# A change to a kernel

A Trainium2 kernel in raw Bass. Each change is traced through the code before it is run; then its result is given, and at the end why.

## The inputs

From the reference program:

~~~python
kernel_name = 'mk_prb_d1_jaxref_r8_47442a'
_drawn_inputs = setup_inputs
def setup_inputs(seed: int=0):
    np.random.seed(seed)
    _w = jnp.asarray
    def _L0_attn_setup():
        import jax, jax.numpy as jnp
        import numpy as np
        B, N, D_MODEL, H = (4, 256, 128, 16)
        key = jax.random.key(seed)
        k1, k2, k3 = jax.random.split(key, 3)
        x = jax.random.normal(k1, (B, N, D_MODEL), dtype=jnp.float32)
        Wqkv = jax.random.normal(k2, (3 * D_MODEL, D_MODEL), dtype=jnp.float32) * 0.02
        bqkv = jnp.zeros((3 * D_MODEL,), dtype=jnp.float32)
        Wo = jax.random.normal(k3, (D_MODEL, D_MODEL), dtype=jnp.float32) * 0.02
        bo = jnp.zeros((D_MODEL,), dtype=jnp.float32)
        return {'x': x, 'Wqkv': Wqkv, 'bqkv': bqkv, 'Wo': Wo, 'bo': bo}
    _L0_attn_in = _L0_attn_setup()
    def _L0_ffn_setup():
        import jax, jax.numpy as jnp
        import numpy as np
        B, S, E, H, NE, TOP_K = (4, 256, 128, 256, 8, 2)
        key = jax.random.key(seed)
        ks = jax.random.split(key, 5)
        s = 0.02
        return {'x': jax.random.normal(ks[0], (B, S, E), jnp.float32), 'w1': jax.random.normal(ks[1], (NE, E, H), jnp.float32) * s, 'b1': jnp.zeros((NE, H), jnp.float32), 'w2': jax.random.normal(ks[2], (NE, H, H), jnp.float32) * s, 'b2': jnp.zeros((NE, H), jnp.float32), 'w3': jax.random.normal(ks[3], (NE, H, E), jnp.float32) * s, 'b3': jnp.zeros((NE, E), jnp.float32), 'gate_w': jax.random.normal(ks[4], (E, NE), jnp.float32) * s, 'gate_b': jnp.zeros((NE,), jnp.float32)}
    _L0_ffn_in = _L0_ffn_setup()
    _d = {'L0_attn_x': _L0_attn_in['x'], 'L0_attn_Wqkv': _L0_attn_in['Wqkv'], 'L0_attn_bqkv': _L0_attn_in['bqkv'], 'L0_attn_Wo': _L0_attn_in['Wo'], 'L0_attn_bo': _L0_attn_in['bo'], 'L0_ffn_w1': _L0_ffn_in['w1'], 'L0_ffn_b1': _L0_ffn_in['b1'], 'L0_ffn_w2': _L0_ffn_in['w2'], 'L0_ffn_b2': _L0_ffn_in['b2'], 'L0_ffn_w3': _L0_ffn_in['w3'], 'L0_ffn_b3': _L0_ffn_in['b3'], 'L0_ffn_gate_w': _L0_ffn_in['gate_w'], 'L0_ffn_gate_b': _L0_ffn_in['gate_b']}
    _x0 = _d['L0_attn_x']
    _d['L0_attn_x'] = jax.random.normal(jax.random.fold_in(jax.random.key(seed), 1), (16, 512, 128), dtype=_x0.dtype)
    del _x0
    return _d
def setup_inputs(seed=0):
    import zlib
    import numpy as np
    out = dict(_drawn_inputs(seed))
    spreads = {'L0_attn_bqkv': (0.0, 0.357),
     'L0_attn_bo': (0.0, 0.1),
     'L0_ffn_b1': (0.0, 0.8),
     'L0_ffn_b2': (0.0, 0.8),
     'L0_ffn_b3': (0.0, 0.334),
     'L0_ffn_gate_b': (0.0, 0.474)}
    factors = {'L0_attn_Wqkv': 8.0,
     'L0_ffn_w1': 8.0,
     'L0_ffn_w2': 8.0,
     'L0_ffn_w3': 8.0,
     'L0_ffn_gate_w': 2.89}
    for name, (base, spread) in spreads.items():
        noise = np.random.default_rng([zlib.crc32(name.encode()), seed]).standard_normal(out[name].shape)
        drawn = base * np.exp(spread * noise) if base else spread * noise
        out[name] = jnp.asarray(drawn.astype(out[name].dtype))
    for name, factor in factors.items():
        out[name] = (out[name] * factor).astype(out[name].dtype)
    return out
~~~

## The kernel

This version passes the check below. Parts that the changes do not touch are left out, as marked.

~~~python
import concourse.bass as bass
from concourse import mybir
from contextlib import ExitStack
F32, BF16, I32, U32 = mybir.dt.float32, mybir.dt.bfloat16, mybir.dt.int32, mybir.dt.uint32
ALU, ACT, AX = mybir.AluOpType, mybir.ActivationFunctionType, mybir.AxisListType
P = 128
HEADS, HD = 16, 8
NB, SEQ, D = 16, 512, 128
CH = SEQ // P
TILES = NB * CH
NE, HID = 8, 256
SPLITS = 3
STACK = SPLITS * SPLITS * HD
SROWS = STACK + SPLITS
QUAD = 4
UNITS = HEADS // QUAD * CH
VW = 9 * HEADS + 24
SLOT = 256
ETILES = 72
WCOLS = HID + 2 * HID + 2 * D + D + 4
W2AT, W3AT, B3AT, BIAT = HID, 3 * HID, 3 * HID + 2 * D, 3 * HID + 3 * D
MOE0, MOE1, PER = 4, 10, 12
WBUFS, XBUFS = 4, 3
# ... lines 24 to 27 left out
def build_block_kernel(nc, x, wq, wk, wv, wo, bq, bk, bv, bo, gate_w, gate_b, wall, ident, tri, iota, prio, out):
    with ExitStack() as ctx:
        def sb(name, shape, dt=F32):
            return ctx.enter_context(nc.sbuf_tensor(name, shape, dt))
        def sem(name):
            return ctx.enter_context(nc.semaphore(name))
        xn = sb("xn", [P, TILES, D])
# ... lines 35 to 39 left out
        prio_s, iota_s = sb("prio_s", [P, NE]), sb("iota_s", [P, ETILES])
        stats, small = sb("stats", [P, TILES, 6]), sb("small", [P, 6, TILES])
        gate1, gate2 = sb("gate1", [P, TILES]), sb("gate2", [P, TILES])
        slots = sb("slots", [P, 2, TILES], U32)
        etile = sb("etile", [P, ETILES], U32)
        xq_rows = sb("xq_rows", [P, CH, D])
        xqT, xvT = sb("xqT", [P, SEQ]), sb("xvT", [P, SEQ])
        qk_f, qk_r = sb("qk_f", [P, 2, SEQ]), sb("qk_r", [P, SEQ])
        parts = sb("parts", [P, 2, SPLITS, SEQ], BF16)
        qstack = [sb(f"qstack{i}", [P, HEADS, SEQ], BF16) for i in range(2)]
# ... lines 50 to 61 stand in the diff
        xT = [sb(f"xT{i}", [P, SLOT]) for i in range(2)]
        h1, h2 = sb("h1", [P, 2, SLOT]), sb("h2", [P, 2, SLOT])
# ... lines 64 to 68 left out
                                 .rearrange("p (s i t) -> p s i t", s=2, i=SPLITS) for g in range(2)]
        first_xT = [xqT, xvT, xqT]
# ... lines 71 to 76 stand in the diff
        tri_b, ones_b = flat(xs[1])[:, 0:64].bitcast(BF16), flat(xs[1])[:, 64:128].bitcast(BF16)
        tri_f = flat(xs[2])[:, 0:P]
        v3 = lambda a: a.rearrange("p (t e) -> p t e", e=NE)
        tok = lambda a: a[:, :, None].to_broadcast([P, TILES, NE])
        per_e = lambda a: a[:, None, :].to_broadcast([P, TILES, NE])
        col = [flat(ys[k // 4])[:, k % 4 * TILES:(k % 4 + 1) * TILES] for k in range(8)]
        logit, shifted, ex, w_gate = wide[0:4]
        picks, rank = wide[4:6], wide[6]
# ... lines 85 to 87 left out
        psS = ctx.enter_context(nc.psum_tensor("psS", [P, 4, 512], F32))
        psM = ctx.enter_context(nc.psum_tensor("psM", [P, 2, 512], F32))
        psV = ctx.enter_context(nc.psum_tensor("psV", [P, 512], F32))
# ... lines 91 to 93 left out
        stack_d = nc.dram_tensor("stack_rows", [2, 2, HEADS, STACK, SEQ], BF16, kind="Internal").ap()
# ... lines 95 to 102 left out
        LN_GROUPS = 4
        s_const, s_zero, s_cst, s_zset = sem("s_const"), sem("s_zero"), sem("s_cst"), sem("s_zset")
        s_gpad = sem("s_gpad")
        s_ones = sem("s_ones")
        ROWS = 16 * 2 * SPLITS
        CLEAR = 8 * P
        CONSTANTS = 16 * 14
# ... lines 110 to 116 stand in the diff
        s_gdve, s_gpool = sem("s_gdve"), sem("s_gpool")
        s_etile = sem("s_etile")
        s_base = sem("s_base")
        s_pick, s_rank, s_ranked, s_slots = sem("s_pick"), sem("s_rank"), sem("s_ranked"), sem("s_slots")
        s_xqrow, s_xqt, s_xq = sem("s_xqrow"), sem("s_xqt"), sem("s_xq")
        s_keep, s_xvT = sem("s_keep"), sem("s_xvT")
        s_qp, s_kp, s_qf, s_kf = sem("s_qp"), sem("s_kp"), sem("s_qf"), sem("s_kf")
        s_part, s_rows = sem("s_part"), sem("s_rows")
        s_stack = [[sem(f"s_stack{i}{q}") for q in range(HEADS // QUAD)] for i in range(2)]
        s_vp, s_v = sem("s_vp"), sem("s_v")
        s_mxmm, s_mx, s_mp = sem("s_mxmm"), sem("s_mx"), sem("s_mp")
        s_mt, s_mT, s_mw, s_mrow = sem("s_mt"), sem("s_mT"), sem("s_mw"), sem("s_mrow")
        s_st, s_exp, s_pvu, s_ot = sem("s_st"), sem("s_exp"), sem("s_pvu"), sem("s_ot")
# ... lines 130 to 136 stand in the diff
        s_xt, s_xT, s_h1m, s_h1 = sem("s_xt"), sem("s_xT"), sem("s_h1m"), sem("s_h1")
        s_h2m, s_h2, s_ym, s_y = sem("s_h2m"), sem("s_h2"), sem("s_ym"), sem("s_y")
        s_gath = [sem(f"s_gath{i}") for i in range(2)]
        s_out = [sem(f"s_out{i}") for i in range(2)]
        AHEAD = 1
# ... lines 142 to 156 stand in the diff
            aux = aux[6:]
            for t in range(PER):
# ... lines 159 to 167 left out
        def turned_out(c, moe):
            return (psV[:, :], psM[:, 1, :], psM[:, 0, :], psX[:, :])[c] if moe else psS[:, c, :]
        def settle(eng):
            eng.sem_inc(s_settled, 1)
        def has_qk(b):
# ... lines 173 to 187 stand in the diff
            return max(UNITS * MOE1 + PACE * g + 7, UNITS * (g + 1) + 1)
# ... lines 189 to 198 stand in the diff
                body(b, b // 2, b % 2, MOE0 <= b < MOE1)
        block = ctx.enter_context(nc.Block())
        @block.sync
        def _(sp):
            for dst, src in ((xn[:, 0:2 * CH, :].rearrange("p (b c) d -> p b (c d)", c=CH), x_v[0:2]),
                             (xn[:, 2 * CH:4 * CH, :].rearrange("p (b c) d -> p b (c d)", c=CH), x_v[2:4])):
                sp.dma_start(dst, src.rearrange("b p k -> p b k")).then_inc(s_x[0], 16)
# ... lines 206 to 215 left out
            def clear(first, last):
                for r in range(first * CLEAR, last * CLEAR, CLEAR):
                    sp.dma_start(xs_d[r:r + CLEAR, :].rearrange("(p r) d -> p (r d)", p=P)
                                 .rearrange("p (i k) -> p i k", i=2),
                                 zeros[:, None, :].to_broadcast([P, 2, SEQ])).then_inc(s_zero, 16)
# ... lines 221 to 249 left out
            def expert_of(n):
                return sp.value_load(etile[0:1, bass.ds(n, 1)], min_val=0, max_val=NE - 1)
            def load_weights(e, t):
                sp.dma_start(w_e[t % WBUFS][:, :], wall[bass.ds(e, 1)].rearrange("e p n -> (e p) n")) \
                    .then_inc(s_w[t % WBUFS], 16)
# ... lines 255 to 262 stand in the diff
                write_rows(g, g // 2, g % 2, first_parts[g])
                if g < 2:
                    sp.wait_ge(s_rows, ROWS * (g + 1))
# ... lines 266 to 278 stand in the diff
                    sp.wait_ge(s_vp, b + 1)
                    settle(sp)
                    sp.wait_ge(s_keep, 16 * min(b + 2, NB - 1))
                    settle(sp)
                    sp.dma_start(xvT[:, :], xt_d[bass.ds(b + 1, 1)].rearrange("b p t -> (b p) t")).then_inc(s_xvT, 16)
                sp.wait_ge(s_res, AHEAD + b)
                sp.dma_start(xres[:, :, :].rearrange("p c d -> p (c d)"),
                             x_v[bass.ds(b, 1)].rearrange("b p k -> (b p) k")).then_inc(s_xres, 16)
# ... lines 287 to 339 left out
        def _(pool):
            def split(g, qk_f=qk_f, parts=parts, first=False):
                if not first:
                    pool.wait_ge(s_rows, ROWS * g)
                for side, s_f in ((0, s_qf), (1, s_kf)):
                    pool.wait_ge(s_f, g + 1)
                    settle(pool)
                    f, part = qk_f[:, side, :], [parts[:, side, i, :] for i in range(SPLITS)]
# ... lines 348 to 350 left out
                    pool.tensor_tensor(qk_r[:, :], f, part[0], ALU.subtract).then_inc(s_part, 1)
                    pool.wait_ge(s_part, at + 2)
                    settle(pool)
                    pool.tensor_scalar(part[1], qk_r[:, :], 1.0, 0.0, ALU.mult, ALU.add).then_inc(s_part, 1)
                    pool.wait_ge(s_part, at + 3)
                    pool.tensor_tensor(part[2], qk_r[:, :], part[1], ALU.subtract).then_inc(s_part, 1)
                    pool.wait_ge(s_part, at + 4)
            done = [0]
            def link(ins):
# ... lines 360 to 389 stand in the diff
                    link(pool.tensor_tensor(b_[:, n * NE:], a[:, n * NE:], a[:, :-n * NE], ALU.add))
# ... lines 391 to 397 stand in the diff
                    over_experts(col[4 + k], v3(tmp))
                    ins = pool.tensor_scalar(slots[:, k, :], col[4 + k], 1.0, 0.0, ALU.mult, ALU.add)
                    if k == 0:
                        link(ins)
                ins.then_inc(s_slots, 1)
            def paced(unit):
                pool.wait_ge(s_exp, 2 * unit)
            def scatter(t):
# ... lines 406 to 412 stand in the diff
                t = CH * g + c
                for k in range(2):
                    pool.indirect_dma_start(
                        out=gathered[g % 2][:, CH * k + c, :], out_offset=None, in_=ys_d,
                        in_offset=bass.IndirectOffsetOnAxis(ap=slots[:, k, t:t + 1], axis=0)) \
                        .then_inc(s_gath[g % 2], 16)
            def combine(g):
# ... lines 420 to 423 left out
                whole = outbuf[g % 2]
                for k in range(2):
                    rows = gathered[g % 2][:, CH * k:CH * (k + 1), :]
                    for c in range(CH):
                        t = CH * g + c
                        pool.tensor_scalar(rows[:, c, :], rows[:, c, :], (gate1, gate2)[k][:, t:t + 1], 0.0,
# ... lines 430 to 436 stand in the diff
            def add_bias(b):
                pool.wait_ge(s_xres, 16 * (b + 1))
                pool.tensor_tensor(xres[:, :, :], xres[:, :, :], bo_s[:, None, :].to_broadcast([P, CH, D]),
                                   ALU.add).then_inc(s_xb, 1)
            pool.memset(zeros, 0.0).then_inc(s_zset, 1)
            pool.wait_ge(s_zset, 1)
            pool.memset(v_s[0][:, :, :], 1.0).then_inc(s_ones, 1)
# ... lines 444 to 462 stand in the diff
                for u in range(UNITS if not moe else 0):
                    now = UNITS * b + u
                    for t in range(TILES):
                        if scatter_unit(t) == now:
                            paced(now)
# ... lines 468 to 476 left out
                    if u == UNITS // 2:
                        add_bias(b)
                if moe:
# ... lines 480 to 485 stand in the diff
        @block.scalar
        def _(act):
            def deviation(i):
# ... lines 489 to 496 stand in the diff
                    act.wait_ge(s_xqt, b + 4)
                    act.wait_ge(s_keep, 16 * (b + 2))
                    act.activation(xqT[:, :], psX[:, :], ACT.Copy).then_inc(s_xq, 1)
                elif kind == "q_proj":
                    act.wait_ge(s_qp, b + 4)
                    act.wait_ge(s_part, 8 * (b + 3))
                    act.activation(qk_f[:, 0, :], psM[:, 1, :], ACT.Identity, bias=bq_s[:, 0:1]).then_inc(s_qf, 1)
# ... lines 504 to 518 left out
            def gate_out(i):
# ... lines 520 to 522 left out
                act.activation(gate_T[i % 2], psV[:, :], ACT.Copy).then_inc(s_lt, 1)
            deviation(0)
            for g in range(3):
# ... lines 526 to 528 left out
                act.activation(first_xT[g][:, :], psS[:, g, :], ACT.Copy).then_inc(s_xq, 1)
                act.wait_ge(s_qp, g + 1)
# ... lines 531 to 539 stand in the diff
                act.activation(gate_xT[g % 4], psS[:, g % 3, :], ACT.Copy).then_inc(s_gx, 1)
                if g % 4 == 0 and g:
                    gate_out(g // 4 - 1)
# ... lines 543 to 551 stand in the diff
                for u in range(UNITS):
                    for half in range(2):
                        act.wait_ge(s_st, 2 * UNITS * b + 2 * u + half + 1)
                        if u >= CH and half == 0:
                            act.wait_ge(s_pvu, UNITS * b + u - CH + 1)
                        act.activation(probs[:, u % CH, 2 * half:2 * half + 2, :],
                                       psS[:, 2 * half:2 * half + 2, :], ACT.Exp, scale=SCALE).then_inc(s_exp, 1)
# ... lines 559 to 566 left out
        def _(pe):
# ... lines 568 to 594 left out
            def step(kind, t, b, par, moe=False):
# ... lines 596 to 601 left out
                elif kind == "max_turn":
                    pe.wait_ge(s_mp, 4 * (b + 2))
                    settle(pe)
# ... lines 605 to 612 stand in the diff
                    pe.matmul(psX[:, :], wk_s[:, :], xqT[:, :], start=True, stop=True).then_inc(s_kp, 1)
                elif kind == "v_proj":
                    pe.wait_ge(s_xvT, 16 * (b + 1))
                    pe.wait_ge(s_mx, 4 * HEADS * (b + 2))
                    for c in range(CH):
                        mm = pe.matmul(psM[:, 0, c * P:(c + 1) * P], xvT[:, c * P:(c + 1) * P], wv_s[:, :],
                                       start=True, stop=True)
                    mm.then_inc(s_vp, 1)
# ... lines 621 to 639 left out
                else:
# ... lines 641 to 658 left out
                    elif kind == "mid":
# ... lines 660 to 662 left out
                        for c in range(2):
                            for k in range(2):
                                at = W2AT + k * HID + c * P
                                mm = pe.matmul(psS[:, 1, c * SLOT:(c + 1) * SLOT], w[:, at:at + P], h1[:, k, :],
                                               start=(k == 0), stop=(k == 1))
                        mm.then_inc(s_h2m, 1)
                    elif kind == "down":
# ... lines 670 to 672 left out
                        for c in range(2):
                            for k in range(2):
                                at = W3AT + k * D
                                mm = pe.matmul(psS[:, 3, c * P:(c + 1) * P], h2[:, k, c * P:(c + 1) * P],
                                               w[:, at:at + D], start=(k == 0), stop=(k == 1))
# ... lines 678 to 684 stand in the diff
                pe.wait_ge(s_xq, g + 1)
                if g:
                    pe.wait_ge(s_qf, g)
                pe.matmul(psM[:, 1, :], wq_s[:, :], first_xT[g][:, :], start=True, stop=True).then_inc(s_qp, 1)
# ... lines 689 to 691 left out
                if g == 0:
                    for c in range(CH):
                        mm = pe.matmul(psM[:, 0, c * P:(c + 1) * P], xqT[:, c * P:(c + 1) * P], wv_s[:, :],
                                       start=True, stop=True)
                    mm.then_inc(s_vp, 1)
# ... lines 697 to 703 stand in the diff
                if 0 < g <= NB and g % 4 == 0:
                    pe.wait_ge(s_gx, g)
                    if g > 4:
                        pe.wait_ge(s_lt, g // 4 - 1)
                    for j in range(4):
                        mm = pe.matmul(psV[32 * j:32 * (j + 1), :], gw_s[:, :], gate_xT[j], start=True, stop=True,
                                       tile_position=(0, 32 * j))
                    mm.then_inc(s_logit, 1)
                if 4 < g <= NB + 1 and g % 4 == 1:
                    four = g // 4 - 1
# ... lines 714 to 716 left out
                    for c in range(CH):
                        mm = pe.transpose(psS[:, 3, c * P:(c + 1) * P], gate_T[four % 2][:, c * P:(c + 1) * P],
                                          ident_s[:, :])
                    mm.then_inc(s_ltt, 1)
# ... lines 721 to 723 left out
            for g in range(GATES_FIRST):
                gate(g)
            for h in range(HEADS):
                gate(GATES_FIRST + h)
                max_tiles(0, 0, 0, CH * h, CH * (h + 1))
# ... lines 729 to 740 stand in the diff
                tiles = [min(4 * HEADS, 4 * HEADS * u // MAX_UNITS) for u in range(UNITS + 1)]
                for u in range(UNITS):
# ... lines 743 to 771 left out
        def _(dve):
            done = [0]
            def link(ins):
                done[0] += 1
                ins.then_inc(s_dve, 1)
                dve.wait_ge(s_dve, done[0])
# ... lines 778 to 781 left out
            def statistics(i):
                t0, t1 = TILES // LN_GROUPS * i, TILES // LN_GROUPS * (i + 1)
                dve.wait_ge(s_x[i], 16 * 2)
                for t in range(t0, t1):
                    ins = dve.bn_stats(stats[:, t, :], xn[:, t, :])
                link(ins)
                st = stats[:, t0:t1, :]
                mean, tmp, var, sq = (small[:, k, t0:t1] for k in (0, 1, 2, 5))
                dve.tensor_tensor(sq, st[:, :, 1], st[:, :, 4], ALU.subtract)
                dve.tensor_tensor(tmp, st[:, :, 2], st[:, :, 5], ALU.add)
                link(dve.tensor_tensor(mean, st[:, :, 1], st[:, :, 4], ALU.add))
                dve.tensor_scalar(mean, mean, 0.5, None, ALU.mult)
                link(dve.tensor_tensor(sq, sq, sq, ALU.mult))
# ... lines 795 to 808 stand in the diff
                    dve.reduce_max(mx[:, c, h:h + 1], max_banks[(CH * h + c) % 3], AX.X).then_inc(s_mx, 1)
            def split_max(g):
                part = [mparts[:, :, HEADS * i:HEADS * (i + 1)] for i in range(SPLITS)]
                dve.wait_ge(s_mx, 4 * HEADS * (g + 1))
                dve.tensor_scalar(part[0], mx[:, :, :], -1.0, None, ALU.mult).then_inc(s_mp, 1)
                dve.wait_ge(s_mp, 4 * g + 1)
                dve.scalar_tensor_tensor(out=mr[:, :, :], in0=mx[:, :, :], scalar=-1.0, in1=part[0], op0=ALU.mult,
                                         op1=ALU.subtract).then_inc(s_mp, 1)
# ... lines 817 to 820 left out
            def step(kind, t, b, par, moe=False):
# ... lines 822 to 832 left out
                elif kind in ("out0", "out1", "out2", "out3"):
                    c = int(kind[3])
                    src = turned_out(c, moe).rearrange("p (h e) -> p h e", e=32)
                    dve.wait_ge(s_outt, CH * b + c + 1)
                    dve.reciprocal(rden[:, c, :], src[:, :, HD]).then_inc(s_rd, 1)
                    dve.wait_ge(s_rd, CH * b + c + 1)
                    dve.tensor_tensor(att[:, c, :].rearrange("p (h e) -> p h e", e=HD), src[:, :, 0:HD],
                                      rden[:, c, :, None].to_broadcast([P, HEADS, HD]), ALU.mult).then_inc(s_norm, 1)
# ... lines 841 to 849 stand in the diff
                    dve.wait_ge(s_xt, n + 1)
                    dve.tensor_copy(xT[t % 2][:, :], psS[:, 2, 0:SLOT]).then_inc(s_xT, 1)
                elif kind == "down":
                    n = PER * (b - MOE0) + t
                    dve.wait_ge(s_ym, n + 1)
                    dve.wait_ge(s_yst[t % XBUFS], 16 * AHEAD + 16 * (PER // XBUFS * (b - MOE0) + t // XBUFS))
# ... lines 856 to 867 stand in the diff
                    dst = logit[:, NE * CH * (4 * i + j):NE * CH * (4 * i + j + 1)].rearrange("p (c e) -> p c e", e=NE)
# ... lines 869 to 892 stand in the diff
                count = counts[:, 0:NE]
                link(dve.tensor_reduce(count, wide[1].rearrange("p (t e) -> p e t", e=NE), AX.X, ALU.add))
                link(dve.tensor_scalar(ints, count, float(SLOT - 1), None, ALU.add))
                link(dve.tensor_single_scalar(ints, ints, SLOT.bit_length() - 1, ALU.logical_shift_right))
                link(dve.tensor_copy(counts[:, 0:NE], ints))
                link(dve.tensor_copy(counts[:, NE:2 * NE], ints))
                p, r, n = NE, 2 * NE, 1
                while n < NE:
                    dve.tensor_copy(counts[:, r:r + n], counts[:, p:p + n])
                    link(dve.tensor_tensor(counts[:, r + n:r + NE], counts[:, p + n:p + NE], counts[:, p:p + NE - n],
                                           ALU.add))
                    p, r, n = r, (r % (3 * NE)) + NE, 2 * n
                link(dve.tensor_copy(end, counts[:, p:p + NE]))
                link(dve.tensor_tensor(base, end, counts[:, 0:NE], ALU.subtract))
                dve.tensor_scalar(base, base, float(SLOT), None, ALU.mult).then_inc(s_base, 1)
                c = stats[:, :, :].rearrange("p t k -> p (t k)")
                for t0 in range(0, ETILES, ETILES // 2):
                    n = ETILES // 2
                    marks = v3(c[:, 0:n * NE])
                    link(dve.tensor_tensor(marks, iota_s[:, t0:t0 + n, None].to_broadcast([P, n, NE]),
                                           end[:, None, :].to_broadcast([P, n, NE]), ALU.is_ge))
                    link(dve.tensor_reduce(c[:, n * NE:n * NE + n], marks, AX.X, ALU.add))
                    ins = dve.tensor_scalar(etile[:, t0:t0 + n], c[:, n * NE:n * NE + n], float(NE - 1), None, ALU.min)
                    if t0 == 0:
                        link(ins)
# ... lines 918 to 923 stand in the diff
            dve.tensor_copy(tri_b, tri_f)
# ... lines 925 to 950 stand in the diff
                if has_next(b):
# ... lines 952 to 957 stand in the diff
    import concourse.bacc as bacc
# ... lines 959 to 961 left out
    rows = get("L0_attn_Wqkv").reshape(HEADS, 3, HD, D)
    bias = get("L0_attn_bqkv").reshape(HEADS, 3, HD)
# ... lines 964 to 971 left out
        b2.reshape(NE, 2, P).transpose(0, 2, 1)], axis=2)
# ... lines 973 to 988 left out
~~~

## The check

Each version is built for the chip and then run in the instruction-level simulator with its race detector on. The run must end, and the outputs must be finite and agree with the reference within bounds. A version can fail by a data race, a semaphore race, a deadlock, NaN or inf, wrong values, a read of memory that it has not written, or a refusal by the build. The simulator fills memory that was never written with NaN and refuses most reads of bytes that still belong to an earlier tile. The race detector takes semaphore waits and drains, with what follows from them, as order. Queue order serves between TensorE's matmuls and transposes, except in the row-tile case below; on another engine it does not order a compute instruction's write after an earlier compute instruction's read, whatever the distance. It also counts as data races, when nothing orders them, two engines on one PSUM bank and 32-partition quadrant, reads included; two matmuls from different row tiles of one tiling mode into one bank and quadrant; and two Pool instructions in which different Q7 cores both read or both write the same 16 partitions, the cores being counted from each operand's start partition. A wait on an engine's compute instruction covers its earlier compute instructions. Most reads of SBUF or PSUM bytes last written under another tensor's name are refused, padding included.

## Change 1, to the kernel above

~~~diff
--- before.py
+++ after.py
@@ -50,12 +50,13 @@
         kstack = [sb(f"kstack{i}", [P, HEADS, SEQ], BF16) for i in range(2)]
         v_s = [sb(f"v_s{i}", [P, CH, VW]) for i in range(2)]
         probs = sb("probs", [P, CH, QUAD, SEQ])
-        mx, mr = sb("mx", [P, CH, HEADS]), sb("mr", [P, CH, HEADS])
+        mx = sb("mx", [P, CH, HEADS])
         mparts = sb("mparts", [P, CH, SPLITS * HEADS], BF16)
         mT = sb("mT", [SPLITS * HEADS, SEQ], BF16)
         ot = sb("ot", [P, HEADS // QUAD, SEQ])
         rden, att = sb("rden", [P, CH, HEADS]), sb("att", [P, CH, D])
         attT, xres = sb("attT", [P, SEQ]), sb("xres", [P, CH, D])
+        res0 = sb("res0", [P, CH, D])
         w_e = [sb(f"w_e{i}", [P, WCOLS]) for i in range(WBUFS)]
         xs = [sb(f"xs{i}", [P, 2, D]) for i in range(XBUFS)]
         ys = [sb(f"ys{i}", [P, 2, D]) for i in range(XBUFS)]
@@ -71,6 +72,7 @@
         gate_xT = [blocks(10 + i, 1) for i in range(4)]
         gate_T = [blocks(14 + i, 1) for i in range(2)]
         flat = lambda a: a[:, :, :].rearrange("p c d -> p (c d)")
+        mr = small[:, 0, :].rearrange("p (c h) -> p c h", c=CH)
         wide = [w_e[i][:, k * SEQ:(k + 1) * SEQ] for i in range(3) for k in range(2)] + [flat(h2)]
         zeros = flat(h1)
         pair_b = flat(xs[0]).bitcast(BF16)
@@ -110,7 +112,9 @@
         s_x = [sem(f"s_x{i}") for i in range(LN_GROUPS)]
         s_dve, s_pool = sem("s_dve"), sem("s_pool")
         s_var, s_sd = sem("s_var"), sem("s_sd")
-        s_xn = sem("s_xn")
+        s_centred = sem("s_centred")
+        s_xn = [sem(f"s_xn{i}") for i in range(LN_GROUPS)]
+        s_rstd = sem("s_rstd")
         s_gxt, s_gx, s_logit = sem("s_gxt"), sem("s_gx"), sem("s_logit")
         s_lt, s_ltt, s_lread = sem("s_lt"), sem("s_ltt"), sem("s_lread")
         s_gshift, s_gexp, s_gsum = sem("s_gshift"), sem("s_gexp"), sem("s_gsum")
@@ -130,7 +134,7 @@
         s_outt, s_rd, s_norm = sem("s_outt"), sem("s_rd"), sem("s_norm")
         s_att, s_attT, s_wo = sem("s_att"), sem("s_attT"), sem("s_wo")
         s_xres, s_xb, s_res = sem("s_xres"), sem("s_xb"), sem("s_res")
-        s_scat = [sem(f"s_scat{i}") for i in range(4)]
+        s_scat = [sem(f"s_scat{g}") for g in range(NB)]
         s_w = [sem(f"s_w{i}") for i in range(WBUFS)]
         s_xs = [sem(f"s_xs{i}") for i in range(XBUFS)]
         s_yst = [sem(f"s_yst{i}") for i in range(XBUFS)]
@@ -142,15 +146,15 @@
         s_half, s_comb = sem("s_half"), sem("s_comb")
         s_weigh = sem("s_weigh")
         s_settled = sem("s_settled")
-        GATES_FIRST = 11
+        GATES_FIRST = 4
         MAX_UNITS = 15
-        AUX = ["max_turn", "pv_last", "xq_turn", "out0", "out1", "out2", "out3", "q_proj", "v_proj",
+        AUX = ["max_turn", "rank", "pv_last", "xq_turn", "out0", "out1", "out2", "out3", "q_proj", "v_proj",
                "att_turn", "k_proj", "wo"]
         AUX_MOE = ["max_turn", "v_proj", "pv_last", "xq_turn", "q_proj", "k_proj",
                    "out0", "out1", "out2", "out3", "att_turn", "wo"]
         def between(b, moe):
             if not moe:
-                return [(a, None) for a in AUX if (has_qk(b) or a not in ("xq_turn", "q_proj", "k_proj"))
+                return [(a, None) for a in AUX if (a != "rank" or b == 0) and (has_qk(b) or a not in ("xq_turn", "q_proj", "k_proj"))
                         and (has_next(b) or a not in ("max_turn", "v_proj"))]
             aux = [(a, None) for a in AUX_MOE]
             steps = aux[0:3] + [("slot_turn", 0), aux[3], ("slot_turn", 1), ("up", 0)] + aux[4:6]
@@ -173,15 +177,12 @@
             return b + 3 < NB
         def has_next(b):
             return b + 1 < NB
-        SEGMENTS = (0, 4, 8, 12, NB)
-        def segment(g):
-            return sum(g >= first for first in SEGMENTS[1:-1])
         def scattered_all(eng):
-            for i in range(len(SEGMENTS) - 1):
-                eng.wait_ge(s_scat[i], 2 * 16 * CH * (SEGMENTS[i + 1] - SEGMENTS[i]))
+            for g in range(NB):
+                eng.wait_ge(s_scat[g], 2 * 16 * CH)
         PACE = 5
         def scatter_unit(t):
-            return 3 + t * 12 // 16 if t < UNITS else UNITS - 1 + (t - UNITS) * 47 // 48
+            return 20 + t * 42 // TILES
         def gather_unit(g):
             return UNITS * MOE1 + PACE * g
         def combine_unit(g):
@@ -189,10 +190,9 @@
         def steps_of(b, u):
             now = UNITS * b + u
             return [(g, 2 * (now - combine_unit(g))) for g in range(NB - 1)
-                    if isinstance(b, int) and 0 <= now - combine_unit(g) < CH]
+                    if 0 <= now - combine_unit(g) < CH]
         def stored(b, q):
-            return [g for g in range(NB) if isinstance(b, int) and b < NB
-                    and max(0, -(-(combine_unit(g) + CH - UNITS * b) // CH)) == q
+            return [g for g in range(NB) if max(0, -(-(combine_unit(g) + CH - UNITS * b) // CH)) == q
                     and combine_unit(g) + CH > UNITS * b - CH * (q == 0)]
         def batches(body):
             for b in range(NB):
@@ -255,8 +255,6 @@
             def load_rows(n, t):
                 sp.dma_start(xs[t % XBUFS][:, :, :].rearrange("p c d -> p (c d)"),
                              xs_v[bass.ds(n, 1)].rearrange("n p k -> (n p) k")).then_inc(s_xs[t % XBUFS], 16)
-            sp.wait_ge(s_zset, 1)
-            clear(0, 6)
             for g in range(3):
                 if g:
                     keep_rows(g, first_xT[g])
@@ -266,13 +264,15 @@
                     sp.wait_ge(s_ones, 2 * (g + 1))
                     for q in range(HEADS // QUAD):
                         read_rows(g, q)
-                clear((6, 8, 10)[g], (8, 10, 18)[g])
+            sp.wait_ge(s_zset, 1)
+            clear(0, 18)
             write_max(0, 0)
             read_max(0, 0)
             def body(b, i, par, moe):
                 if has_qk(b):
                     if not moe:
-                        sp.wait_ge(s_xn, LN_GROUPS)
+                        for i in range(LN_GROUPS):
+                            sp.wait_ge(s_xn[i], 1)
                     sp.wait_ge(s_xqt, b + 3)
                     sp.dma_start(xq_rows[:, :, :], xn[:, bass.ds(CH * (b + 3), CH), :]).then_inc(s_xqrow, 16)
                 if has_next(b):
@@ -360,30 +360,37 @@
                 done[0] += 1
                 ins.then_inc(s_pool, 1)
                 pool.wait_ge(s_pool, done[0])
-            def over_experts(dst, src, last=link):
+            def over_experts(dst, src, op=ALU.add, last=link):
                 four = flat(ys[2])[:, 0:4 * TILES].rearrange("p (t e) -> p t e", e=4)
                 two = flat(xs[2])[:, P:P + 2 * TILES].rearrange("p (t e) -> p t e", e=2)
-                link(pool.tensor_tensor(four, src[:, :, 0:4], src[:, :, 4:8], ALU.add))
-                link(pool.tensor_tensor(two, four[:, :, 0:2], four[:, :, 2:4], ALU.add))
-                last(pool.tensor_tensor(dst[:, :, None], two[:, :, 0:1], two[:, :, 1:2], ALU.add))
+                link(pool.tensor_tensor(four, src[:, :, 0:4], src[:, :, 4:8], op))
+                link(pool.tensor_tensor(two, four[:, :, 0:2], four[:, :, 2:4], op))
+                last(pool.tensor_tensor(dst[:, :, None], two[:, :, 0:1], two[:, :, 1:2], op))
             def route():
-                w, tmp = w_gate, wide[1]
-                pool.wait_ge(s_gdve, 1)
+                w = w_gate
+                pool.wait_ge(s_lread, NB // 4)
+                over_experts(col[0], v3(logit), ALU.max)
                 pool.tensor_tensor(v3(shifted), v3(logit), tok(col[0]), ALU.subtract).then_inc(s_gshift, 1)
                 pool.wait_ge(s_gexp, 1)
-                over_experts(col[1], v3(ex), lambda ins: ins.then_inc(s_gsum, 1))
-                pool.wait_ge(s_gdve, 2)
-                pool.tensor_tensor(v3(w), v3(ex), tok(col[2]), ALU.mult).then_inc(s_gpool, 1)
+                over_experts(col[1], v3(ex), ALU.add, lambda ins: ins.then_inc(s_gsum, 1))
+                pool.wait_ge(s_gdve, 1)
+                link(pool.tensor_tensor(v3(w), v3(ex), tok(col[2]), ALU.mult))
                 for k in range(2):
-                    pool.wait_ge(s_gdve, 3 + 2 * k)
-                    pool.tensor_tensor(v3(rank), v3(rank), per_e(prio_s[:, :]), ALU.mult).then_inc(s_gpool, 1)
-                    pool.wait_ge(s_gdve, 4 + 2 * k)
+                    gate = (gate1, gate2)[k]
+                    over_experts(gate[:, :], v3(w), ALU.max)
+                    link(pool.tensor_tensor(v3(rank), v3(w), tok(gate[:, :]), ALU.is_equal))
+                    link(pool.tensor_tensor(v3(rank), v3(rank), per_e(prio_s[:, :]), ALU.mult))
+                    over_experts(col[3], v3(rank), ALU.max)
+                    link(pool.tensor_tensor(v3(picks[k]), v3(rank), tok(col[3]), ALU.is_equal))
                     if k == 0:
                         link(pool.tensor_tensor(w, w, picks[0], ALU.subtract))
-                        pool.tensor_tensor(w, w, picks[0], ALU.subtract).then_inc(s_gpool, 1)
+                        link(pool.tensor_tensor(w, w, picks[0], ALU.subtract))
                 pool.tensor_tensor(pair_b, picks[0], picks[1], ALU.add).then_inc(s_pick, 1)
+            def place():
+                tmp = wide[1]
                 in_tile, total = wide[0:2]
                 pool.wait_ge(s_ranked, 3)
+                pool.wait_ge(s_base, 1)
                 a, b_, n = wide[2], wide[3], 1
                 while n < TILES:
                     link(pool.tensor_scalar(b_[:, 0:n * NE], a[:, 0:n * NE], 1.0, 0.0, ALU.mult, ALU.add))
@@ -391,7 +398,6 @@
                     a, b_, n = b_, a, 2 * n
                 link(pool.tensor_tensor(rank, a, total, ALU.subtract))
                 link(pool.tensor_tensor(rank, rank, in_tile, ALU.add))
-                pool.wait_ge(s_base, 1)
                 link(pool.tensor_tensor(v3(rank), v3(rank), per_e(base), ALU.add))
                 for k in range(2):
                     link(pool.tensor_tensor(tmp, picks[k], rank, ALU.mult))
@@ -406,7 +412,7 @@
                 for k in range(2):
                     pool.indirect_dma_start(
                         out=xs_d, out_offset=bass.IndirectOffsetOnAxis(ap=slots[:, k, t:t + 1], axis=0),
-                        in_=xn[:, t, :], in_offset=None).then_inc(s_scat[segment(t // CH)], 16)
+                        in_=xn[:, t, :], in_offset=None).then_inc(s_scat[t // CH], 16)
             def gather(g, c):
                 if g >= 2 and c == 0:
                     pool.wait_ge(s_comb, g - 1)
@@ -430,7 +436,7 @@
                                            ALU.mult, ALU.add).then_inc(s_weigh, 1)
                     pool.wait_ge(s_weigh, CH * (2 * g + k + 1))
                     if k == 0:
-                        pool.tensor_tensor(whole, rows, xn[:, CH * g:CH * (g + 1), :], ALU.add).then_inc(s_half, 1)
+                        pool.tensor_tensor(whole, rows, res0[:, :, :] if g == 0 else xn[:, CH * g:CH * (g + 1), :], ALU.add).then_inc(s_half, 1)
                     else:
                         pool.wait_ge(s_half, g + 1)
                         pool.tensor_tensor(whole, whole, rows, ALU.add).then_inc(s_comb, 1)
@@ -444,19 +450,15 @@
             pool.wait_ge(s_ones, 1)
             pool.memset(kstack[0][64:96, :, :], 1.0).then_inc(s_ones, 1)
             pool.wait_ge(s_ones, 2)
+            pool.memset(kstack[1][64:96, :, :], 1.0).then_inc(s_ones, 1)
+            pool.wait_ge(s_ones, 3)
+            pool.memset(v_s[1][:, :, :], 1.0).then_inc(s_ones, 1)
+            pool.wait_ge(s_ones, 4)
             for g in range(3):
                 split(g, first_f[g], first_parts[g], True)
-                if g == 0:
-                    pool.memset(kstack[1][64:96, :, :], 1.0).then_inc(s_ones, 1)
-                    pool.wait_ge(s_ones, 3)
-                    pool.memset(v_s[1][:, :, :], 1.0).then_inc(s_ones, 1)
-                    pool.wait_ge(s_ones, 4)
             def body(b, i, par, moe):
-                if not moe and b == 0:
+                if b == 0:
                     route()
-                    pool.wait_ge(s_slots, 1)
-                    pool.wait_ge(s_zero, 16 * ETILES * SLOT // CLEAR)
-                    pool.wait_ge(s_xn, LN_GROUPS)
                 if b == MOE1:
                     for n in range(XBUFS):
                         pool.wait_ge(s_yst[n], 16 * AHEAD + 16 * ETILES // XBUFS)
@@ -480,6 +482,12 @@
                     add_bias(b)
                 if has_qk(b):
                     split(b + 3)
+                if b == 0:
+                    place()
+                    pool.wait_ge(s_slots, 1)
+                    pool.wait_ge(s_zero, 16 * ETILES * SLOT // CLEAR)
+                    for i in range(LN_GROUPS):
+                        pool.wait_ge(s_xn[i], 1)
             pool.wait_ge(s_const, CONSTANTS)
             batches(body)
             combine(NB - 1)
@@ -489,8 +497,22 @@
                 act.wait_ge(s_var, i + 1)
                 t0, t1 = TILES // LN_GROUPS * i, TILES // LN_GROUPS * (i + 1)
                 act.activation(small[:, 3, t0:t1], small[:, 2, t0:t1], ACT.Sqrt).then_inc(s_sd, 1)
+            def normalise(i):
+                act.wait_ge(s_rstd, 2 * (i + 1))
+                for t in range(TILES // LN_GROUPS * i, TILES // LN_GROUPS * (i + 1)):
+                    act.activation(xn[:, t, :], xn[:, t, :], ACT.Identity, bias=small[:, 1, t:t + 1]) \
+                        .then_inc(s_centred, 1)
+                for n, t in enumerate(range(TILES // LN_GROUPS * i, TILES // LN_GROUPS * (i + 1))):
+                    if n == 0:
+                        act.wait_ge(s_centred, TILES // LN_GROUPS * (i - 1))
+                    ins = act.activation(xn[:, t, :], xn[:, t, :], ACT.Copy, scale=small[:, 4, t:t + 1])
+                ins.then_inc(s_xn[i], 1)
             def step(kind, t, b):
-                if kind == "pv_last":
+                if kind == "rank":
+                    act.wait_ge(s_rank, 1)
+                    for dst, j in ((wide[0], 0), (wide[1], 1), (wide[2], 1)):
+                        act.activation(dst, psM[:, j, :], ACT.Copy).then_inc(s_ranked, 1)
+                elif kind == "pv_last":
                     act.wait_ge(s_pvu, UNITS * (b + 1))
                     act.activation(ot[:, 3, :], psV[:, :], ACT.Copy).then_inc(s_ot, 1)
                 elif kind == "xq_turn":
@@ -531,9 +553,11 @@
                 act.activation(first_f[g][:, 0, :], psM[:, 1, :], ACT.Identity, bias=bq_s[:, 0:1]).then_inc(s_qf, 1)
                 act.wait_ge(s_kp, g + 1)
                 act.activation(first_f[g][:, 1, :], psX[:, :], ACT.Identity, bias=bk_s[:, 0:1]).then_inc(s_kf, 1)
+            for i in range(1, LN_GROUPS):
+                deviation(i)
             for g in range(NB):
-                if g % 4 == 0 and g // 4 + 1 < LN_GROUPS:
-                    deviation(g // 4 + 1)
+                if g in (4, 8):
+                    normalise(g // 4 + 1)
                 act.wait_ge(s_gxt, g + 1)
                 if g >= 4:
                     act.wait_ge(s_logit, g // 4)
@@ -543,9 +567,6 @@
             gate_out(NB // 4 - 1)
             act.wait_ge(s_gshift, 1)
             act.activation(ex, shifted, ACT.Exp).then_inc(s_gexp, 1)
-            act.wait_ge(s_rank, 1)
-            for dst, i in ((wide[0], 0), (wide[1], 1), (wide[2], 1)):
-                act.activation(dst, psM[:, i, :], ACT.Copy).then_inc(s_ranked, 1)
             act.wait_ge(s_ltt, NB // 4)
             act.wait_ge(s_rows, 3 * ROWS)
             def body(b, i, par, moe):
@@ -605,8 +626,15 @@
                     for c in range(CH):
                         mm = pe.transpose(psMT[0:SPLITS * HEADS, c * P:(c + 1) * P], mparts[:, c, :], ident_b[:, :])
                     mm.then_inc(s_mt, 1)
+                elif kind == "rank":
+                    pe.wait_ge(s_pick, 1)
+                    pe.wait_ge(s_mx, 4 * HEADS * (b + 2))
+                    for j, m in enumerate((tri_b, ones_b)):
+                        mm = pe.matmul(psM[:, j, :], m, pair_b, start=True, stop=True)
+                    mm.then_inc(s_rank, 1)
                 elif kind == "q_proj":
                     pe.wait_ge(s_xq, b + 4)
+                    pe.wait_ge(s_ranked, 3)
                     pe.wait_ge(s_mx, 4 * HEADS * (b + 2))
                     pe.matmul(psM[:, 1, :], wq_s[:, :], xqT[:, :], start=True, stop=True).then_inc(s_qp, 1)
                 elif kind == "k_proj":
@@ -678,7 +706,7 @@
                         mm.then_inc(s_ym, 1)
             pe.wait_ge(s_const, CONSTANTS)
             pe.wait_ge(s_gpad, 1)
-            pe.wait_ge(s_xn, 1)
+            pe.wait_ge(s_xn[0], 1)
             for g in range(3):
                 turn_rows(psS[:, g, :], xn[:, CH * g:CH * (g + 1), :], s_xqt)
             for g in range(3):
@@ -697,7 +725,7 @@
             def gate(g):
                 if g < NB:
                     if g % 4 == 0:
-                        pe.wait_ge(s_xn, g // 4 + 1)
+                        pe.wait_ge(s_xn[g // 4], 1)
                     if g >= 3:
                         pe.wait_ge(s_gx, g - 2)
                     turn_rows(psS[:, g % 3, :], xn[:, CH * g:CH * (g + 1), :], s_gxt)
@@ -729,12 +757,6 @@
             pe.wait_ge(s_lread, NB // 4)
             pe.wait_ge(s_cst, 1)
             step("max_turn", None, -1, 1)
-            pe.wait_ge(s_pick, 1)
-            pe.wait_ge(s_mx, 4 * HEADS)
-            for i, m in enumerate((tri_b, ones_b)):
-                mm = pe.matmul(psM[:, i, :], m, pair_b, start=True, stop=True)
-            mm.then_inc(s_rank, 1)
-            pe.wait_ge(s_ranked, 3)
             pe.wait_ge(s_mT, 1)
             def body(b, i, par, moe):
                 pe.wait_ge(s_mrow, 16 * (b + 1))
@@ -795,14 +817,18 @@
                 link(dve.tensor_scalar(sq, sq, 0.25, EPS, ALU.mult, ALU.add))
                 dve.scalar_tensor_tensor(out=var, in0=tmp, scalar=1.0 / D, in1=sq, op0=ALU.mult,
                                          op1=ALU.add).then_inc(s_var, 1)
+            def invert(i):
+                t0, t1 = TILES // LN_GROUPS * i, TILES // LN_GROUPS * (i + 1)
+                dve.wait_ge(s_sd, i + 1)
+                dve.reciprocal(small[:, 4, t0:t1], small[:, 3, t0:t1]).then_inc(s_rstd, 1)
+                dve.tensor_scalar(small[:, 1, t0:t1], small[:, 0, t0:t1], -1.0, None, ALU.mult).then_inc(s_rstd, 1)
             def normalise(i):
                 t0, t1 = TILES // LN_GROUPS * i, TILES // LN_GROUPS * (i + 1)
-                dve.wait_ge(s_sd, i + 1)
-                link(dve.reciprocal(small[:, 4, t0:t1], small[:, 3, t0:t1]))
+                dve.wait_ge(s_rstd, 2 * (i + 1))
                 for t in range(t0, t1):
                     ins = dve.tensor_scalar(xn[:, t, :], xn[:, t, :], small[:, 0, t:t + 1], small[:, 4, t:t + 1],
                                             ALU.subtract, ALU.mult)
-                ins.then_inc(s_xn, 1)
+                ins.then_inc(s_xn[i], 1)
             def max_unit(g, h):
                 for c in range(CH):
                     dve.wait_ge(s_mxmm, 4 * HEADS * g + CH * h + c + 1)
@@ -841,9 +867,9 @@
                 elif kind == "wo":
                     dve.wait_ge(s_wo, b + 1)
                     dve.wait_ge(s_xb, b + 1)
-                    if b < MOE1:
-                        scattered(b)
-                    dve.tensor_tensor(xn[:, bass.ds(CH * b, CH), :], psV[:, :].rearrange("p (c d) -> p c d", d=D),
+                    if b:
+                        dve.wait_ge(s_scat[b], 2 * 16 * CH)
+                    dve.tensor_tensor(res0[:, :, :] if b == 0 else xn[:, bass.ds(CH * b, CH), :], psV[:, :].rearrange("p (c d) -> p c d", d=D),
                                       xres[:, :, :], ALU.add).then_inc(s_res, 1)
                 elif kind == "slot_turn":
                     n = PER * (b - MOE0) + t
@@ -856,12 +882,6 @@
                     w = w_e[t % WBUFS][:, B3AT:B3AT + D]
                     dve.tensor_tensor(ys[t % XBUFS][:, :, :], psS[:, 3, 0:2 * D].rearrange("p (c d) -> p c d", d=D),
                                       w[:, None, :].to_broadcast([P, 2, D]), ALU.add).then_inc(s_y, 1)
-            def scattered(b):
-                if is_moe[0]:
-                    scattered_all(dve)
-                else:
-                    dve.wait_ge(s_scat[0], 2 * 16 * CH * (SEGMENTS[1] - SEGMENTS[0]))
-            is_moe = [False]
             def read_logits(i):
                 dve.wait_ge(s_ltt, i + 1)
                 for j in range(4):
@@ -869,24 +889,6 @@
                     src = psS[:, 3, :].rearrange("p (c j e) -> p j c e", c=CH, j=4)[:, j, :, 0:NE]
                     ins = dve.tensor_tensor(dst, src, gb_s[:, None, :].to_broadcast([P, CH, NE]), ALU.add)
                 ins.then_inc(s_lread, 1)
-            ROUTED = (6, 8, 9, 10, 11, 13)
-            def route(n):
-                if n == 0:
-                    dve.wait_ge(s_lread, NB // 4)
-                    dve.tensor_reduce(col[0], v3(logit), AX.X, ALU.max).then_inc(s_gdve, 1)
-                elif n == 1:
-                    dve.wait_ge(s_gsum, 1)
-                    dve.reciprocal(col[2], col[1]).then_inc(s_gdve, 1)
-                else:
-                    k = n // 2 - 1
-                    gate = (gate1, gate2)[k]
-                    dve.wait_ge(s_gpool, n - 1)
-                    if n % 2 == 0:
-                        link(dve.tensor_reduce(gate[:, :], v3(w_gate), AX.X, ALU.max))
-                        dve.tensor_tensor(v3(rank), v3(w_gate), tok(gate[:, :]), ALU.is_equal).then_inc(s_gdve, 1)
-                    else:
-                        link(dve.tensor_reduce(col[3], v3(rank), AX.X, ALU.max))
-                        dve.tensor_tensor(v3(picks[k]), v3(rank), tok(col[3]), ALU.is_equal).then_inc(s_gdve, 1)
             def place_experts():
                 dve.wait_ge(s_ranked, 2)
                 ints = counts[:, 4 * NE:5 * NE].bitcast(I32)
@@ -918,6 +920,7 @@
                 ins.then_inc(s_etile, 1)
             dve.memset(gw_s[:, NE:32], 0.0).then_inc(s_gpad, 1)
             statistics(0)
+            invert(0)
             normalise(0)
             dve.wait_ge(s_const, CONSTANTS)
             dve.tensor_copy(ident_b[:, :], ident_s[:, :])
@@ -925,26 +928,21 @@
             dve.memset(ones_b, 1.0).then_inc(s_cst, 1)
             dve.wait_ge(s_ones, 1)
             step("v_proj", None, -1, 1)
-            statistics(1)
             for i in range(1, LN_GROUPS):
-                if i + 1 < LN_GROUPS:
-                    statistics(i + 1)
-                normalise(i)
-            for i in range(NB // 4):
-                if 4 * i + 5 < GATES_FIRST:
-                    read_logits(i)
+                statistics(i)
+            for i in range(1, LN_GROUPS):
+                invert(i)
+            normalise(1)
             for h in range(HEADS):
                 max_unit(0, h)
-                if (h + GATES_FIRST) % 4 == 1 and h + GATES_FIRST <= NB + 1:
+                if (h + GATES_FIRST) % 4 == 1 and 4 < h + GATES_FIRST <= NB + 1:
                     read_logits((h + GATES_FIRST) // 4 - 1)
-                if h in ROUTED:
-                    route(ROUTED.index(h))
             split_max(0)
             step("max_turn", None, -1, 1)
-            place_experts()
+            dve.wait_ge(s_gsum, 1)
+            dve.reciprocal(col[2], col[1]).then_inc(s_gdve, 1)
             dve.wait_ge(s_ones, 4)
             def body(b, i, par, moe):
-                is_moe[0] = moe
                 for u in range(UNITS):
                     if has_next(b):
                         max_unit(b + 1, u)
@@ -952,6 +950,8 @@
                     split_max(b + 1)
                 for kind, t in between(b, moe):
                     step(kind, t, b, par, moe)
+                    if b == 0 and kind == "v_proj":
+                        place_experts()
             batches(body)
 def kernel(**inputs):
     import numpy as np
~~~

### Trace

**Step 1. Hunks in order.**
1. `mr` loses its own tensor; `res0` [P, CH, D] is added (2048 bytes against 256 freed).
2. `mr = small[:, 0, :]` viewed as [P, 4, 16].
3. `s_xn` becomes four semaphores; `s_centred`, `s_rstd` are new; `s_scat` becomes one per batch.
4. `GATES_FIRST` 11→4; a "rank" step enters `AUX`, for b == 0 only; segments go; `scatter_unit` changes; guards leave `steps_of` and `stored`.
5. SP: all clears follow the three row groups; four `s_xn` waits.
6. Pool: routing moves entirely there; `place` is split off and runs at the end of body 0; memsets move; combine(0) reads `res0`.
7. ACT: `normalise` for groups 2 and 3, the "rank" copies, `deviation` for groups 1 to 3 all ahead of the gate loop.
8. PE: "rank" step on psM banks 0 and 1; `q_proj` waits `s_ranked`.
9. DVE: `invert`; `normalise` only for 0 and 1; `route` gone; `place_experts` after v_proj of body 0; `wo` writes `res0` for b == 0.

**Step 2. Does `mr` overwrite a mean still needed?** `small` row 0 holds 64 means, 4·16 = 64 values. Readers of the means are `invert` and DVE `normalise(0)`, `normalise(1)`; ACT reads rows 1, 2 and 4. `split_max(0)` writes `mr` only after `dve.wait_ge(s_mp, 4 * g + 1)`, raised by a DVE instruction later than those reads. A wait on it covers them. Bytes stay under the name `small`.

**Step 3. Statistics and inversion.** `invert(i)` overwrites row 1, formerly `tmp`. The last reader of `tmp` raises `s_var`; ACT waits it, raises `s_sd`; `invert` waits `s_sd` ≥ i+1. The mean's 0.5 scaling precedes a linked `sq` multiply. `s_rstd` counts 2, 4, 6, 8; each normalise waits 2(i+1), which covers both row 1 and row 4.

**Step 4. ACT's in-place passes.** i = 2 at g = 4: wait `s_rstd` ≥ 6, sixteen centring writes raise `s_centred` to 16, then `wait_ge(s_centred, 16 * 1)` precedes the first scaling. i = 3 at g = 8: the wait is 32, the count 16+16. Read-after-write is closed for every tile. Raw rows arrived under `s_x[i]`, waited by DVE before its `s_rstd` increments. Bias and scale are [128, 1] pointers, which the Trainium skill's ScalarE page allows. (x−mean)·rstd has the same value as before.

**Step 5. Can the start deadlock?** DVE: `statistics(0)`, `invert(0)`, `normalise(0)`, v_proj, then statistics 1 to 3, then `invert(1)` waiting `s_sd` ≥ 2. ACT reaches `deviation(1)` after its three projections, whose printed lines need PE and not DVE's later work. `s_var` 2 to 4 is already coming. Then PE gate(0..3) needs `s_xn[0]`; gate(4) needs `s_xn[1]` from DVE; gate(8) needs `s_xn[2]`, issued by ACT at g = 4 before its wait for transpose 5; gate(12) needs `s_xn[3]`, issued at g = 8. No cycle.

**Step 6. Logit reads.** Transposes of four gates occur in gate(5), (9), (13), (17), thus h = 1, 5, 9, 13. DVE reads at (h+4) % 4 == 1 and 4 < h+4 ≤ 17: h = 1, 5, 9, 13. Four reads, four transposes. PE's gate(h+4) precedes its max tiles of the same h, so `max_unit(0, h)` cannot hold the transpose back.

**Step 7. Routing on Pool.** `wait_ge(s_lread, 4)`; `col[0]` linked; `shifted` raises `s_gshift`; ACT exponentiates and raises `s_gexp`; the sum raises `s_gsum`. DVE's reciprocal follows `split_max(0)` and the first "max_turn" and waits `s_gsum`; `s_gdve` = 1 releases Pool. Are the scratch strips overwritten early? `two` is last read unlinked for `col[1]`, but `s_gdve` ≥ 1 follows `s_gsum`. Every later instruction up to `pair_b` goes through `link`. All operands are SBUF over 128 partitions, so each Q7 core uses its own rows. Shapes: `gate[:, :, None]` is [P, 64, 1], matching `two`'s halves.

**Step 8. The rank matmuls.** PE waits `s_pick` ≥ 1 and `s_mx` ≥ 128, all maxima for batch 1, then writes psM banks 0 and 1. ACT waits `s_rank` and copies three times. Could v_proj write bank 0 during the copy? Its printed waits are only `s_xvT` and `s_mx`. In `AUX`, q_proj comes earlier on PE and has `pe.wait_ge(s_ranked, 3)`; has_qk(0) holds. The steps between use psV, psX and psS. Bank 0 is safe. `wide[0..2]` are free: the last readers precede `s_pick`.

**Step 9. place_experts and place.** DVE reads `wide[1]` after `s_ranked` ≥ 2. Pool writes `tmp = wide[1]` after `s_base` ≥ 1, now waited at the top, which covers that read. The prefix loop runs n = 1 to 32, six swaps, ending in `wide[2]`. Pool reaches place after split(3), which needs q_proj and k_proj of body 0. PE's q_proj needs ACT's rank copies, which need Pool's route at the start of body 0. No cycle; DVE's place_experts waits only for rank.

**Step 10. Scatter and residual.** t = 0 gives unit 20, t = 31 gives 40, t = 63 gives 61: all in bodies 1 to 3, where scatter runs. Every group gets 4·2·16 = 128 on its own semaphore. wo(0) writes `res0`, so group 0 of `xn` is never overwritten before its scatter. wo(1) waits `s_scat[1]` ≥ 128; tiles 4 to 7 go at units 22 to 24, inside body 1 and before its final steps. wo(2) needs tile 11, unit 27; wo(4) tile 19, unit 32. Pool's pacing depends on ACT's exponentials, and through them at most on the wo of an earlier body, not on the one that waits for these scatters.

**Step 11. Clears and ones.** `clear(0, 18)` raises `s_zero` to 288; the Pool wait is 16·72·256/1024 = 288. Moved memsets bring `s_ones` to 4 earlier, within all printed waits.

**Step 12. Guards and names.** `stored` at b = 16 would give g = 15 only at q = 2; with q = 0 it is empty. In SP's body `for i in range(LN_GROUPS)` rebinds the parameter `i` to 3. The printed lines after it use `b`; the remainder of the body is left out, so a use of `i` there cannot be judged. Pool's similar loop ends its body.

**Step 13. Space.** Growth is 1792 bytes. Several tensors are in left-out lines, so no total can be formed; moving `mr` into `small` lowers the need.

**Step 14. Weighing.** No printed line leaves an access unordered or a wait unmet. The riskiest new access is the rank pair in psM, closed by `pe.wait_ge(s_ranked, 3)` ahead of q_proj and v_proj. Remaining doubts are SP's rebound `i`, which could make a hang, and SBUF space. The forecast is a pass.

Verdict before the run: it passes the check (chance of passing: 68 in 100).

### Result

The version was refused by the build.

~~~text
AssertionError: tensor_tensor on nc.gpsimd: max with in0 dt.float32, in1 dt.float32 and out dt.float32 has no Pool-engine datapath: with a floating-point out the Pool engine runs only pow, or add, subtract and mult on floating-point inputs (neuron-cc: NCC_IBIR766 "the Pool engine only supports pow/add/subtract/mult for float TensorTensor", or NCC_IXCG966 / NCC_IXCG083 when in0 is a 32- or 64-bit integer); use nc.vector.tensor_tensor
  line 199, in batches: body(b, b // 2, b % 2, MOE0 <= b < MOE1)
  line 461, in body: route()
  line 372, in route: over_experts(col[0], v3(logit), ALU.max)
  line 366, in over_experts: link(pool.tensor_tensor(four, src[:, :, 0:4], src[:, :, 4:8], op))
~~~

## Trying a fix

The build refuses a float32 `max` in `pool.tensor_tensor`. Line 461 calls `route()`, line 372 `over_experts(col[0], v3(logit), ALU.max)`, and line 366 issues the instruction. The change set this off by moving the routing's reductions from the Vector engine to Pool and passing `op` through. The maxima into `gate` and `col[3]` fall under the same rule, and so do both `ALU.is_equal` instructions: the message grants Pool only pow, add, subtract and mult with a float output. A repair can supply maxima and comparisons on the Vector engine, with `s_gdve` and `s_gpool` carrying the alternation. Steps 0 and 1 must precede DVE's body, because ACT waits `s_gshift` before its own; the other four fit into body 0, ahead of the "rank" step. The arithmetic stays on Pool, and `place` stays where the change put it.

~~~diff
--- before.py
+++ after.py
@@ -369,21 +369,17 @@
             def route():
                 w = w_gate
-                pool.wait_ge(s_lread, NB // 4)
-                over_experts(col[0], v3(logit), ALU.max)
+                pool.wait_ge(s_gdve, 1)
                 pool.tensor_tensor(v3(shifted), v3(logit), tok(col[0]), ALU.subtract).then_inc(s_gshift, 1)
                 pool.wait_ge(s_gexp, 1)
                 over_experts(col[1], v3(ex), ALU.add, lambda ins: ins.then_inc(s_gsum, 1))
-                pool.wait_ge(s_gdve, 1)
-                link(pool.tensor_tensor(v3(w), v3(ex), tok(col[2]), ALU.mult))
+                pool.wait_ge(s_gdve, 2)
+                pool.tensor_tensor(v3(w), v3(ex), tok(col[2]), ALU.mult).then_inc(s_gpool, 1)
                 for k in range(2):
-                    gate = (gate1, gate2)[k]
-                    over_experts(gate[:, :], v3(w), ALU.max)
-                    link(pool.tensor_tensor(v3(rank), v3(w), tok(gate[:, :]), ALU.is_equal))
-                    link(pool.tensor_tensor(v3(rank), v3(rank), per_e(prio_s[:, :]), ALU.mult))
-                    over_experts(col[3], v3(rank), ALU.max)
-                    link(pool.tensor_tensor(v3(picks[k]), v3(rank), tok(col[3]), ALU.is_equal))
+                    pool.wait_ge(s_gdve, 3 + 2 * k)
+                    pool.tensor_tensor(v3(rank), v3(rank), per_e(prio_s[:, :]), ALU.mult).then_inc(s_gpool, 1)
+                    pool.wait_ge(s_gdve, 4 + 2 * k)
                     if k == 0:
                         link(pool.tensor_tensor(w, w, picks[0], ALU.subtract))
-                        link(pool.tensor_tensor(w, w, picks[0], ALU.subtract))
+                        pool.tensor_tensor(w, w, picks[0], ALU.subtract).then_inc(s_gpool, 1)
                 pool.tensor_tensor(pair_b, picks[0], picks[1], ALU.add).then_inc(s_pick, 1)
             def place():
@@ -890,4 +886,21 @@
                     ins = dve.tensor_tensor(dst, src, gb_s[:, None, :].to_broadcast([P, CH, NE]), ALU.add)
                 ins.then_inc(s_lread, 1)
+            def route(n):
+                if n == 0:
+                    dve.wait_ge(s_lread, NB // 4)
+                    dve.tensor_reduce(col[0], v3(logit), AX.X, ALU.max).then_inc(s_gdve, 1)
+                elif n == 1:
+                    dve.wait_ge(s_gsum, 1)
+                    dve.reciprocal(col[2], col[1]).then_inc(s_gdve, 1)
+                else:
+                    k = n // 2 - 1
+                    gate = (gate1, gate2)[k]
+                    dve.wait_ge(s_gpool, n - 1)
+                    if n % 2 == 0:
+                        link(dve.tensor_reduce(gate[:, :], v3(w_gate), AX.X, ALU.max))
+                        dve.tensor_tensor(v3(rank), v3(w_gate), tok(gate[:, :]), ALU.is_equal).then_inc(s_gdve, 1)
+                    else:
+                        link(dve.tensor_reduce(col[3], v3(rank), AX.X, ALU.max))
+                        dve.tensor_tensor(v3(picks[k]), v3(rank), tok(col[3]), ALU.is_equal).then_inc(s_gdve, 1)
             def place_experts():
                 dve.wait_ge(s_ranked, 2)
@@ -940,6 +953,6 @@
             split_max(0)
             step("max_turn", None, -1, 1)
-            dve.wait_ge(s_gsum, 1)
-            dve.reciprocal(col[2], col[1]).then_inc(s_gdve, 1)
+            route(0)
+            route(1)
             dve.wait_ge(s_ones, 4)
             def body(b, i, par, moe):
@@ -947,4 +960,6 @@
                     if has_next(b):
                         max_unit(b + 1, u)
+                    if b == 0 and 2 <= u < 6:
+                        route(u)
                 if has_next(b):
                     split_max(b + 1)
~~~

No float maximum or comparison remains on Pool in the routing. DVE raises `s_gdve` to 6 and Pool raises `s_gpool` to 4, each count met by the other side. Steps 2 to 5 wait only for Pool's `route()`, which opens its body 0, so no cycle is seen, and no tensor is added. The build stopped early, so later faults, such as SP's rebound `i`, SBUF space or a left-out wait, may still show. A pass is somewhat likelier than not. Chance of passing: 60 in 100.

The patched version deadlocked.

~~~text
DeadlockException: Deadlock detected!
simulate(): machine quiescent with 15 timeline(s) still parked — deadlock:
  Core 0: SP waits for an instruction of its own.
  Core 0: SP is stuck at I-188 (EventSemaphore, just before kernel.py:231): s_stack10 (Sem152) is 32 and must be >= 128. SP I-211 (DMACopy, kernel.py:240) would add 16, but comes 16 instructions after this wait, on the same engine; 13 more instructions would
~~~

### A second try, on top of the first

The first fault is gone: the build accepts the kernel, and a second fault that it hid now shows. Step 12 of the trace raised it: in SP's body `for i in range(LN_GROUPS)` rebinds the parameter `i`. For b = 0 `batches` passes i = 0, and the loop leaves 3. SP is stuck just before line 231 until `s_stack10` reaches 128, while it holds 32. The left-out line likely asks 32 * (i + 1): 32 * 4 = 128 with the rebound value, 32 * 1 = 32 with the right one, already met. The addition named, at line 240, comes later on SP itself, so nothing can end the wait. The message is cut after "would". The repair has to keep `i`, so the loop gets another name. Pool's similar loop is the last statement of its body and harms nothing.

~~~diff
--- before.py
+++ after.py
@@ -272,6 +272,6 @@
                 if has_qk(b):
                     if not moe:
-                        for i in range(LN_GROUPS):
-                            sp.wait_ge(s_xn[i], 1)
+                        for group in range(LN_GROUPS):
+                            sp.wait_ge(s_xn[group], 1)
                     sp.wait_ge(s_xqt, b + 3)
                     sp.dma_start(xq_rows[:, :, :], xn[:, bass.ds(CH * (b + 3), CH), :]).then_inc(s_xqrow, 16)
~~~

With `i` still 0 the likely count is 32, which `s_stack10` already holds, so SP goes on past line 231, and the same four `s_xn` semaphores are waited for. Later batches also keep the `i` that `batches` gives them. The rename adds no wait and no space. What remains is a later fault that the deadlock hid, in the scatter, `place` or a left-out wait; a pass is likelier than not. Chance of passing: 74 in 100.

The patched version passed the check.

The run confirms that the renamed loop ends the deadlock and that the whole version passes; it was not run on a chip. The formula 32 * (i + 1) was a guess at a left-out line, and no run shows that line itself. The patch cures both faults for the check. It gives up the part of the change that put the maxima and comparisons on Pool, and `op` in `over_experts` now only takes `ALU.add`. The rename is the only difference between the last two runs; the first try's four hunks were not run apart. One reason in the first try was too wide: ACT's wait for `s_gshift` calls only for step 0 ahead of it, since step 1 waits for `s_gsum`, which follows ACT's exponential.

## Why change 1 failed

Two rules decide the case. The first comes from the builder's message: it limits a Pool `tensor_tensor` with a floating-point out to pow, add, subtract and mult. It rejects the operator whatever the shapes and waits. Before the change, the routing's maxima and `ALU.is_equal` were on DVE.

The second is Python's: a `for` target that bears a parameter's name replaces that parameter for the rest of the call. Before the change SP's body had a single wait there, `sp.wait_ge(s_xn, LN_GROUPS)`, and `i` kept the value that `batches` passed. The refusal hid this fault, because no program was built.

On a chip. The build refuses this version, so no program exists and nothing reaches a chip.

The trace in hindsight. Step 7 went wrong. It checked Pool's new routing with "All operands are SBUF over 128 partitions, so each Q7 core uses its own rows" and with shapes, but never asked whether Pool can execute `ALU.max` or `ALU.is_equal` on float32. Memory and partition legality were taken for operator legality. Step 1 also overstates the move with "routing moves entirely there": DVE keeps the reciprocal and ACT the exponential, as Step 7 itself has it.

The diff gave a strong hint. The kernel before the change sent the maxima, the equality tests and the reciprocal to `dve` and left add, subtract and mult on `pool`; every printed Pool `tensor_tensor` of that kernel uses one of those three operators. That pattern does not prove the rule, but it called for a check.

Step 12 saw that `i` is rebound to 3 and rightly left its use open; Step 14 named the hang that the first try's run then showed. Yet Step 14 called the psM rank pair the riskiest access, kept a forecast of a pass, and its remaining doubts never included the operators. A rebound parameter ahead of left-out lines deserved more weight. Step 10's units for tiles 4 to 7 hold: 20 + 42t // 64 gives 22, 23, 23, 24.

To carry over. When a change moves an elementwise instruction from DVE to Pool, check the operator and dtypes against what Pool executes: by the message, a `tensor_tensor` with a floating-point out may only be pow, or add, subtract or mult on floating-point inputs, so a `tensor_tensor` max or is_equal with such an out stays on DVE. Also check that a new loop variable does not reuse the name of a parameter that later lines may read.
